# A change to a kernel

A Trainium2 kernel in Tile for eight cores. Each change is traced through the code before it is run; then its result is given, and at the end why.

## The inputs

From the reference program:

~~~python
kernel_name = 'mk_flamingo_gated_d1_seqx_r4_7ec5dc'
~~~

The reference program's inputs, by name, type and shape, before any split over the cores:

~~~text
x: bfloat16 [32, 112, 256]
ctx_512: bfloat16 [32, 375, 128]
g_xattn: bfloat16 [1]
g_ffn: bfloat16 [1]
L0_xattn_Wq: bfloat16 [256, 256]
L0_xattn_bq: bfloat16 [256]
L0_xattn_Wk: bfloat16 [128, 256]
L0_xattn_bk: bfloat16 [256]
L0_xattn_Wv: bfloat16 [128, 256]
L0_xattn_bv: bfloat16 [256]
L0_xattn_Wo: bfloat16 [256, 256]
L0_xattn_bo: bfloat16 [256]
L0_ffn_Wg: bfloat16 [256, 8]
L0_ffn_W1: bfloat16 [8, 256, 1024]
L0_ffn_b1: bfloat16 [8, 1024]
L0_ffn_W2: bfloat16 [8, 1024, 256]
L0_ffn_b2: bfloat16 [8, 256]
~~~

## The kernel

This version passes the check below.

~~~python
import numpy as np
import ml_dtypes
import concourse.bass as bass
from concourse import mybir
from concourse.libnrt import CoreAddress, get_dma_mask_from_physical, logical_to_physical_core_id
dt = mybir.dt
AF = mybir.ActivationFunctionType
ALU = mybir.AluOpType
AX = mybir.AxisListType
BF, F32 = dt.bfloat16, dt.float32
ALL = ("core_a", "core_b", "hbm")
NB, LQ, LK, DM, DI, NH, DK = 4, 112, 375, 256, 128, 16, 16
KC = 125
NTOK, CAP, FF = 3584, 896, 1024
ROUNDS = 4
BIG = 8192.0
def input_shard_spec():
    return {
        "x": (ALL, None, None),
        "ctx_512": (ALL, None, None),
        "L0_ffn_W1": (ALL, None, None),
        "L0_ffn_b1": (ALL, None),
        "L0_ffn_W2": (ALL, None, None),
        "L0_ffn_b2": (ALL, None),
    }
def _tables():
    p = np.arange(128)
    bf = np.zeros((128, 704), np.float32)
    bf[:, 0:128] = np.eye(128)
    bf[:, 128:256] = np.arange(128)[None, :]
    bf[:, 256:384] = 1.0
    bf[:, 384:512] = -1.0 * (p[:, None] >= p[None, :])
    bf[:, 512:528] = -0.5 * ((p[:, None] % 16) == np.arange(16)[None, :])
    bf[:, 528:556] = np.arange(28)[None, :]
    bf[:, 576:592] = (p[:, None] % 16) == np.arange(16)[None, :]
    f = np.zeros((128, 160), np.float32)
    f[:, 0:128] = np.eye(128)
    f[:, 128] = p
    f[:, 129:136] = p[:, None] + 128.0 * np.arange(7)[None, :] + BIG + 0.5
    for k in range(ROUNDS):
        w = 2.0 / 33.0 ** (k + 1)
        f[:, 136 + 2 * k : 138 + 2 * k] = w
        f[:, 144 + 2 * k] = (p % 16 + 1) * w
        f[:, 145 + 2 * k] = (p % 16 + 17) * w
    for m in range(4):
        bf[:, 608 + m] = (p // 16) % 4 == m
    return bf.astype(ml_dtypes.bfloat16), f
def kernel(tc, ins, outs):
    nc = tc.nc
    v, a, g, t, sp = nc.vector, nc.scalar, nc.gpsimd, nc.tensor, nc.sync
    tb_np, tf_np = _tables()
    tb_d = nc.inline_tensor(tb_np, name="tabb")
    tf_d = nc.inline_tensor(tf_np, name="tabf")
    Hall = nc.dram_tensor("h_all", [NTOK, DM], BF)
    Dd = nc.dram_tensor("d_own", [NTOK, DM], BF)
    Hv = Hall[:, :].rearrange("(b r p) f -> r p b f", b=NB, r=8)
    Dv = Dd[:, :].rearrange("(b s p) f -> s p b f", b=NB, s=8)
    RG = [list(range(8))]
    with tc.sbuf_pool(name="sb", bufs=1) as sb, tc.psum_pool(name="ps", bufs=1) as ps:
        def S(shape, dtype, name, bufs=1):
            return sb.tile(shape, dtype, name=name, tag=name, bufs=bufs)
        def W(shape, dtype, name):
            return ps.tile(shape, dtype, name=name, tag="w", bufs=3)
        def W2(shape, dtype, name):
            return ps.tile(shape, dtype, name=name, tag="po", bufs=1)
        x_sb = S([LQ, NB, DM], BF, "x_sb")
        ctx = S([KC, 12, DI], BF, "ctx")
        wk = S([128, DM], BF, "wk")
        wv = S([128, DM], BF, "wv")
        wq = S([128, 2, DM], BF, "wq")
        wo = S([128, 2, DM], BF, "wo")
        tb = S([128, 704], BF, "tb")
        tf = S([128, 160], F32, "tf")
        wg = S([128, 2, 8], BF, "wg")
        bqc = S([128, 2], BF, "bqc")
        bvc = S([128, 2], BF, "bvc")
        bor = S([1, DM], BF, "bor")
        gg = S([128, 2], BF, "gg")
        w1 = S([128, 2, FF], BF, "w1")
        w2 = S([128, 8, DM], BF, "w2")
        b1c = S([128, 8], BF, "b1c")
        b2b = S([128, DM], BF, "b2b")
        zt = S([128, 1792], BF, "zt")
        vpad = S([KC, 12, NH, 32], BF, "vpad")
        eps = S([LQ, 1], F32, "eps")
        half = S([LQ, 1], F32, "half")
        phalf = S([128, 1], F32, "phalf")
        ctx_v = ins["ctx_512"][:, :, :].rearrange("b (c p) d -> p (b c) d", p=KC)
        x_v = ins["x"][:, :, :].rearrange("b p d -> p b d")
        sp.dma_start(x_sb[:, 0:1, :], x_v[:, 0:1, :])
        a.dma_start(ctx[:, 0:3, :], ctx_v[:, 0:3, :])
        sp.dma_start(tb[:, 0:128], tb_d[:, 0:128])
        a.dma_start(tb[:, 608:612], tb_d[:, 608:612])
        a.dma_start(wk[:], ins["L0_xattn_Wk"][:, :])
        a.dma_start(ctx[:, 3:12, :], ctx_v[:, 3:12, :])
        sp.dma_start(wq[:], ins["L0_xattn_Wq"][:, :].rearrange("(c p) n -> p c n", p=128))
        g.dma_start(bqc[:], ins["L0_xattn_bq"][:].rearrange("(c p) -> p c", p=128))
        sp.dma_start(tf[:], tf_d[:, :])
        sp.dma_start(x_sb[:, 1:4, :], x_v[:, 1:4, :])
        sp.dma_start(wv[:], ins["L0_xattn_Wv"][:, :])
        sp.dma_start(bvc[:], ins["L0_xattn_bv"][:].rearrange("(c p) -> p c", p=128))
        sp.dma_start(wo[:], ins["L0_xattn_Wo"][:, :].rearrange("(c p) n -> p c n", p=128))
        sp.dma_start(bor[:], ins["L0_xattn_bo"][:].rearrange("(o n) -> o n", o=1))
        sp.dma_start(gg[:, 0:1], ins["g_xattn"][:].rearrange("(o n) -> o n", o=1).broadcast_to([128, 1]))
        sp.dma_start(gg[:, 1:2], ins["g_ffn"][:].rearrange("(o n) -> o n", o=1).broadcast_to([128, 1]))
        sp.dma_start(tb[:, 128:608], tb_d[:, 128:608])
        sp.dma_start(wg[:], ins["L0_ffn_Wg"][:, :].rearrange("(c p) n -> p c n", p=128))
        ident, iota128 = tb[:, 0:128], tb[:, 128:256]
        onesm, ntri = tb[:, 256:384], tb[:, 384:512]
        maska, iota28 = tb[:, 512:528], tb[:, 528:556]
        maskj = tb[:, 576:592]
        identf = tf[:, 0:128]
        fin = S([LQ, NB, 8, DM], BF, "fin")
        L = S([128, NB, LQ], F32, "L")
        Lr = S([128, NB * LQ], F32, "Lr")
        Rcv = S([LQ, NB, 8, DM], BF, "Rcv")
        wu = S([128, 512], BF, "wu")
        v.memset(wu[:], 0.5)
        cm = tc.collective(replica_groups=RG, shared_outs=[Hall[:, :], Lr[:], Rcv[:], fin[:]], sems=13)
        with cm as cc:
            s_h, s_l, s_d, s_f = cc.sems[0:4], cc.sems[4], cc.sems[5:9], cc.sems[9:13]
            xn = S([LQ, NB, DM], BF, "xn")
            xnT = S([128, 2, NB, LQ], BF, "xnT")
            qp = S([128, 2, 4, NB, LQ], BF, "qp")
            q0 = S([128, 2, NB, LQ], BF, "q0")
            bq2 = S([128, 2], F32, "bq2")
            bqm = S([128, 4], F32, "bqm")
            msk = S([128, 4], F32, "msk")
            ctxT = S([128, 12, KC], BF, "ctxT")
            kT = S([128, 2, 12, KC], BF, "kT")
            x1 = S([LQ, NB, DM], F32, "x1")
            hrow = S([LQ, NB, DM], BF, "hrow")
            hT = S([128, 2, NB, LQ], BF, "hT")
            rca = S([LQ, NB, NH], F32, "rca")
            rok = S([LQ, NB, NH], BF, "rok")
            rbad = S([1, NB * NH], BF, "rbad")
            flagf = S([1, 1], F32, "flagf")
            flag = S([1, 1], dt.int32, "flag")
            bo2 = S([1, DM], BF, "bo2")
            bo3 = S([LQ, DM], F32, "bo3")
            xb = S([LQ, NB, DM], F32, "xb")
            ones1 = onesm[0:1, 0:128]
            wgr = S([128, 2, 8, 16], BF, "wgr")
            tg = S([128, 2], F32, "tg")
            b12 = S([128, 8], F32, "b12")
            wgc = S([128, 2, 1], BF, "wgc")
            wgs = S([128, 1], BF, "wgs")
            rr = S([128, 1], F32, "rr")
            lo = S([128, 1], F32, "lo")
            tabk = S([128, 32, 32], BF, "tabk")
            stp = S([128, ROUNDS, 2], F32, "stp")
            jst = S([128, ROUNDS, 2], F32, "jst")
            def stats_v(src):
                st = S([LQ, 6], F32, "lnst", 4)
                mv = S([LQ, 2], F32, "lnmv", 4)
                v.bn_stats(st[:], src)
                v.bn_aggr(mv[:], st[:])
                return mv
            def stats_a(mv):
                rs = S([LQ, 1], F32, "lnrs", 4)
                a.activation(rs[:], mv[:, 1:2], AF.Ln, bias=eps[:])
                a.activation(rs[:], rs[:], AF.Exp, scale=-0.5)
                return mv, rs
            def stats_g(mv):
                rs = S([LQ, 1], F32, "lnrs", 4)
                g.tensor_scalar(rs[:], mv[:, 1:2], 1e-5, None, ALU.add)
                g.tensor_tensor(rs[:], rs[:], half[:], ALU.pow)
                return mv, rs
            def lnapply(eng, src, dst, mr):
                eng.tensor_scalar(dst, src, mr[0][:, 0:1], mr[1][:], ALU.subtract, ALU.mult)
            def x_tr(b):
                pt = W([128, 2, LQ], BF, "ptx")
                for c in range(2):
                    t.transpose(pt[:, c, :], xn[:, b, 128 * c : 128 * c + 128], ident[:LQ, :LQ])
                v.tensor_copy(xnT[:, :, b, :], pt[:])
            def q_mm(b0, b1, hh, eng):
                n = (b1 - b0) * LQ
                pq = W([128, n], F32, "pq")
                for c in range(2):
                    t.matmul(pq[:], wq[:, c, 128 * hh : 128 * hh + 128], xnT[:, c, b0:b1].rearrange("p b i -> p (b i)"), start=c == 0, stop=c == 1)
                dst = q0[:, hh, b0:b1].rearrange("p b i -> p (b i)")
                if eng is a:
                    a.activation(dst, pq[:], AF.Identity, bias=bq2[:, hh : hh + 1])
                else:
                    v.tensor_scalar(dst, pq[:], bq2[:, hh : hh + 1], None, ALU.add)
            def q_mask(b0, b1, hh, eng=g):
                n = b1 - b0
                eng.tensor_tensor(
                    qp[:, hh, :, b0:b1].rearrange("p m b i -> p m (b i)"),
                    q0[:, hh, b0:b1].rearrange("p b i -> p (b i)").unsqueeze(1).broadcast_to([128, 4, n * LQ]),
                    tb[:, 608:612].unsqueeze(2).broadcast_to([128, 4, n * LQ]),
                    ALU.mult,
                )
            def warm(k, n=256, late=False):
                wt = W([128, 512], F32, "wt") if late else ps.tile([128, 512], F32, name="wt", tag="st", bufs=2)
                for _ in range(k):
                    t.matmul(wt[:, 0:n], wu[:, 0:128], wu[:, 0:n], start=True, stop=True)
            def ctx_tr(b, eng):
                pt = W([128, 3, 128], BF, "ptc")
                for c in range(3):
                    t.transpose(pt[:, c, :KC], ctx[:, 3 * b + c, :], ident[:KC, :KC])
                if eng is a:
                    a.activation(ctxT[:, 3 * b : 3 * b + 3, :], pt[:, :, :KC], AF.Copy)
                else:
                    v.tensor_copy(ctxT[:, 3 * b : 3 * b + 3, :], pt[:, :, :KC])
            def k_proj(b, hh, eng):
                pk = W([128, 3 * KC], F32, "pk")
                t.matmul(pk[:], wk[:, 128 * hh : 128 * hh + 128], ctxT[:, 3 * b : 3 * b + 3, :].rearrange("p c k -> p (c k)"), start=True, stop=True)
                dst = kT[:, hh, 3 * b : 3 * b + 3, :].rearrange("p c k -> p (c k)")
                if eng is a:
                    a.activation(dst, pk[:], AF.Copy)
                else:
                    v.tensor_copy(dst, pk[:])
            pks = {}
            def k_mm(b, hh):
                pk = W([128, 3 * KC], F32, "pk")
                t.matmul(pk[:], wk[:, 128 * hh : 128 * hh + 128], ctxT[:, 3 * b : 3 * b + 3, :].rearrange("p c k -> p (c k)"), start=True, stop=True)
                pks[b, hh] = pk
            def k_ev(b, hh):
                a.activation(kT[:, hh, 3 * b : 3 * b + 3, :].rearrange("p c k -> p (c k)"), pks[b, hh][:], AF.Copy)
            def v_proj(b, c):
                pv = W([KC, DM], F32, "pv")
                t.matmul(pv[:], ctxT[:, 3 * b + c, :], wv[:], start=True, stop=True)
                v.tensor_copy(vpad[:, 3 * b + c, :, 0:DK], pv[:].rearrange("p (h d) -> p h d", h=NH))
            sts, pTs, pos_ = {}, {}, {}
            def scores(s):
                b, c, hh = s // 6, s % 6 // 2, s % 2
                st = ps.tile([KC, 2, 512], F32, name="st", tag="st", bufs=2)
                sts[s] = st
                for j in range(2):
                    r0 = 64 * j
                    t.matmul(
                        st[:, j, 0:448].rearrange("p (a i) -> p a i", a=4),
                        kT[r0 : r0 + 64, hh, 3 * b + c, :],
                        qp[r0 : r0 + 64, hh, :, b, :],
                        start=True,
                        stop=True,
                        tile_position=(r0, 0),
                    )
            def expo(s):
                pT = S([KC, 2, 448], BF, "pT", 4)
                pTs[s] = pT
                a.activation(pT[:], sts[s][:, :, 0:448], AF.Exp, scale=0.25)
            def pv_mm(s):
                b, c, hh = s // 6, s % 6 // 2, s % 2
                if s % 6 == 0:
                    pos_[b] = W2([128, 4, LQ], F32, "po")
                po = pos_[b]
                for jj in range(2):
                    G = 2 * hh + jj
                    for j in range(4):
                        t.matmul(
                            po[32 * j : 32 * j + 32, G, :],
                            vpad[:, 3 * b + c, 4 * G + j, :],
                            pTs[s][:, jj, 112 * j : 112 * j + 112],
                            start=s % 6 == 0 and jj == 0,
                            stop=s % 6 == 5 and jj == 1,
                            tile_position=(0, 32 * j),
                        )
            fs = {}
            def f_oT(b):
                oT = S([128, 4, LQ], BF, "oT", 2)
                if b == NB - 1:
                    a.activation(oT[:, 2:4], pos_[b][:, 2:4], AF.Copy)
                    v.tensor_copy(oT[:, 0:2], pos_[b][:, 0:2])
                else:
                    v.tensor_copy(oT[:], pos_[b][:])
                fs[b, "oT"] = oT
            def f_at(b):
                oT = fs[b, "oT"]
                pn = W([LQ, 4, 4, 32], BF, "pn")
                for G in range(4):
                    t.transpose(pn[:, G].rearrange("p j d -> p (j d)"), oT[:, G, :], ident)
                rc = rca[:, b, :]
                pn2 = pn[:].rearrange("p g j d -> p (g j) d")
                v.reciprocal(rc, pn2[:, :, DK])
                at = S([LQ, NH, DK], BF, "at", 2)
                v.tensor_tensor(at[:], pn2[:, :, 0:DK], rc.unsqueeze(2).broadcast_to([LQ, NH, DK]), ALU.mult)
                fs[b, "at"] = at[:]
                if b == NB - 1:
                    rcl = S([LQ, NB, NH], F32, "rcl")
                    v.tensor_scalar(rcl[:], rca[:], 1e-20, 1e20, ALU.max, ALU.min)
                    v.tensor_tensor(rok[:], rcl[:], rca[:], ALU.is_equal)
            def f_flag():
                pfl = W([128, NB * NH], F32, "pfl")
                t.matmul(pfl[:], onesm[:LQ, :], rok[:].rearrange("p b h -> p (b h)"), start=True, stop=True)
                v.tensor_scalar(rbad[:], pfl[0:1, :], LQ - 0.5, 0.0, ALU.is_lt, ALU.add, accum_out=flagf[:])
                v.tensor_copy(flag[:], flagf[:])
            def f_aT(b):
                at = fs[b, "at"]
                pa = W([128, 2, LQ], BF, "pa")
                for c in range(2):
                    t.transpose(pa[:, c, :], at.rearrange("p h d -> p (h d)")[:, 128 * c : 128 * c + 128], ident[:LQ, :LQ])
                aT = S([128, 2, LQ], BF, "aT", 2)
                v.tensor_copy(aT[:], pa[:])
                fs[b, "aT"] = aT
            def f_x1(b):
                aT = fs[b, "aT"]
                py = W([LQ, DM], F32, "py")
                for c in range(2):
                    t.matmul(py[:], aT[:, c, :], wo[:, c, :], start=c == 0, stop=c == 1)
                v.scalar_tensor_tensor(x1[:, b, :], py[:], tg[:LQ, 0:1], xb[:, b, :], ALU.mult, ALU.add)
            def f_st(b):
                mv = stats_v(x1[:, b, :])
                fs[b, "mr"] = (stats_a if b >= NB - 2 else stats_g)(mv)
            def f_ln(b):
                lnapply(v, x1[:, b, :], hrow[:, b, :], fs[b, "mr"])
            def f_hT(b):
                ph = W([128, 2, LQ], BF, "ph")
                for c in range(2):
                    t.transpose(ph[:, c, :], hrow[:, b, 128 * c : 128 * c + 128], ident[:LQ, :LQ])
                v.tensor_copy(hT[:, :, b, :], ph[:])
            def f_L(b):
                pl = W([128, LQ], F32, "pl")
                for c in range(2):
                    t.matmul(pl[:], wgr[:, c].rearrange("p e j -> p (e j)"), hT[:, c, b, :], start=c == 0, stop=c == 1)
                v.tensor_copy(L[:, b, :], pl[:])
            def tg1():
                v.tensor_scalar(tg[:], gg[:], 2.0, 60.0, ALU.mult, ALU.min)
            def tg2():
                a.activation(tg[:], tg[:], AF.Exp)
                v.tensor_scalar(tg[:], tg[:], 1.0, None, ALU.add)
                v.reciprocal(tg[:], tg[:])
                v.tensor_scalar(tg[:], tg[:], -2.0, 1.0, ALU.mult, ALU.add)
            def bo3f():
                pb = W([LQ, DM], F32, "pb3")
                for c in range(2):
                    t.matmul(pb[:], bvc[:, c : c + 1].broadcast_to([128, LQ]), wo[:, c, :], start=c == 0, stop=False)
                t.matmul(pb[:], ones1[:, :LQ], bor[:], start=False, stop=True)
                v.tensor_scalar(bo3[:], pb[:], tg[:LQ, 0:1], None, ALU.mult)
            def xbf(b):
                g.tensor_tensor(xb[:, b], x_sb[:, b, :], bo3[:], ALU.add)
            def tabf():
                g.tensor_copy(tabk[:], iota128[:, 0:32].unsqueeze(2).broadcast_to([128, 32, 32]))
            def misc2a():
                pid = g.partition_id()
                g.tensor_copy(wgc[:], wg[:, :, bass.ds(pid, 1)])
                wg2 = S([128, 2], F32, "wg2")
                g.tensor_tensor(wg2[:], wgc[:].rearrange("p c o -> p (c o)"), wgc[:].rearrange("p c o -> p (c o)"), ALU.mult)
                g.tensor_tensor(wgs[:], wg2[:, 0:1], wg2[:, 1:2], ALU.add)
            def misc2b():
                pw = W([128, 1], F32, "pw")
                t.matmul(pw[:], onesm, wgs[:], start=True, stop=True)
                v.tensor_scalar(rr[:], pw[:], 1e-20, 16.3 * 16.3, ALU.add, ALU.mult)
                g.tensor_tensor(rr[:], rr[:], phalf[:], ALU.pow)
                g.tensor_scalar(lo[:], rr[:], -1.0, None, ALU.mult)
                g.tensor_scalar(stp[:].rearrange("p k t -> p (k t)"), tf[:, 136:144], rr[:], None, ALU.mult)
                g.tensor_scalar(jst[:].rearrange("p k t -> p (k t)"), tf[:, 144:152], rr[:], None, ALU.mult)
            ET = mybir.EngineType
            with tc.manual_schedule(engines={ET.PE, ET.Activation, ET.DVE, ET.Pool}):
                g.memset(eps[:], 1e-5)
                g.memset(half[:], -0.5)
                g.memset(phalf[:], 0.5)
                g.memset(zt[:], 0.0)
                g.memset(vpad[:, 3:12, :, DK:32], 0.0)
                a.preload_act_table_set("natural_log_exp_and_others")
                v.memset(vpad[:, 0:3], 0.0)
                v.memset(vpad[:, 0:3, :, DK : DK + 1], 1.0)
                warm(7, 512)
                v.tensor_copy(bq2[:], bqc[:])
                g.tensor_copy(msk[:], tb[:, 608:612])
                g.tensor_tensor(bqm[:], bqc[:, 1:2].broadcast_to([128, 4]), tb[:, 608:612], ALU.mult)
                mrs = [stats_a(stats_v(x_sb[:, 0, :]))]
                ctx_tr(0, a)
                warm(1)
                lnapply(v, x_sb[:, 0, :], xn[:, 0, :], mrs[0])
                x_tr(0)
                k_proj(0, 0, a)
                warm(2)
                q_mm(0, 1, 0, v)
                pq = W([128, LQ], F32, "pq")
                for c in range(2):
                    t.matmul(pq[:], wq[:, c, 128:256], xnT[:, c, 0, :], start=c == 0, stop=c == 1)
                q_mask(0, 1, 0, v)
                k_proj(0, 1, v)
                warm(3)
                for m in range(4):
                    a.activation(qp[:, 1, m, 0], pq[:], AF.Identity, bias=bqm[:, m : m + 1], scale=msk[:, m : m + 1])
                mrs.append(stats_g(stats_v(x_sb[:, 1, :])))
                g.memset(vpad[:, 3:12, :, DK : DK + 1], 1.0)
                ctx_tr(1, v)
                warm(4)
                scores(0)
                v_proj(0, 0)
                lnapply(v, x_sb[:, 1, :], xn[:, 1, :], mrs[1])
                scores(1)
                F = [[] for _ in range(34)]
                def at_slot(slot, fn, *args):
                    F[slot].append(lambda: fn(*args))
                def st_x(b):
                    mrs.append(stats_g(stats_v(x_sb[:, b, :])))
                def ln_x(b):
                    lnapply(g, x_sb[:, b, :], xn[:, b, :], mrs[b])
                def wgrf():
                    g.tensor_copy(wgr[:], wg[:].unsqueeze(3).broadcast_to([128, 2, 8, 16]))
                def b12f():
                    g.tensor_copy(b12[:], b1c[:])
                plan = [
                    (0, st_x, 2), (0, x_tr, 1), (0, warm, 2, 256, True),
                    (1, v_proj, 0, 1), (1, warm, 2, 256, True), (1, st_x, 3), (1, tg1),
                    (2, q_mm, 1, 2, 0, v), (2, q_mm, 1, 2, 1, v), (2, q_mask, 1, 2, 1), (2, q_mask, 1, 2, 0, v),
                    (3, k_proj, 1, 0, v), (3, k_mm, 1, 1), (3, v_proj, 0, 2), (3, ln_x, 2), (3, tg2),
                    (4, k_ev, 1, 1), (4, ctx_tr, 2, v), (4, ln_x, 3),
                    (5, v_proj, 1, 0), (5, bo3f), (5, xbf, 0),
                    (6, f_oT, 0), (6, x_tr, 2),
                    (7, v_proj, 1, 1),
                    (8, f_at, 0), (8, q_mm, 2, 3, 0, v), (8, q_mm, 2, 3, 1, v), (8, q_mask, 2, 3, 0), (8, q_mask, 2, 3, 1),
                    (9, v_proj, 1, 2), (9, k_proj, 2, 0, v), (9, k_mm, 2, 1),
                    (10, k_ev, 2, 1), (10, f_aT, 0), (10, x_tr, 3), (10, ctx_tr, 3, v), (10, wgrf), (10, xbf, 1),
                    (11, f_x1, 0), (11, v_proj, 2, 0),
                    (12, f_oT, 1), (12, q_mm, 3, 4, 0, v), (12, q_mask, 3, 4, 0),
                    (13, v_proj, 2, 1), (13, f_st, 0), (13, xbf, 2),
                    (14, f_at, 1), (14, q_mm, 3, 4, 1, v), (14, q_mask, 3, 4, 1),
                    (15, v_proj, 2, 2), (15, k_proj, 3, 0, v), (15, k_mm, 3, 1), (15, misc2a),
                    (16, k_ev, 3, 1), (16, f_aT, 1), (16, f_ln, 0), (16, xbf, 3),
                    (17, f_x1, 1), (17, v_proj, 3, 0), (17, f_hT, 0), (17, tabf), (17, b12f),
                    (18, f_oT, 2), (18, f_L, 0),
                    (19, v_proj, 3, 1), (19, f_st, 1),
                    (20, f_at, 2), (20, misc2b),
                    (21, f_aT, 2), (21, v_proj, 3, 2), (21, f_ln, 1),
                    (22, f_x1, 2), (22, f_hT, 1),
                    (23, f_st, 2), (23, f_L, 1),
                    (24, warm, 3, 256, True), (24, f_oT, 3),
                    (25, f_at, 3), (25, warm, 5, 256, True), (25, f_ln, 2),
                    (27, f_aT, 3), (27, f_flag), (27, warm, 2, 256, True), (27, f_hT, 2),
                    (28, f_x1, 3), (28, f_st, 3), (28, f_L, 2), (28, warm, 12, 256, True),
                    (29, f_ln, 3), (30, f_hT, 3), (30, warm, 2, 256, True), (30, f_L, 3), (30, warm, 12, 256, True),
                ]
                for slot, fn, *args in plan:
                    at_slot(slot, fn, *args)
                for s in range(34):
                    if s < 24:
                        expo(s)
                    if s >= 1 and s + 1 < 24:
                        scores(s + 1)
                    if s % 2 == 0 and 2 <= s <= 24:
                        pv_mm(s - 2)
                        pv_mm(s - 1)
                    for f in F[s]:
                        f()
                    if s == 7:
                        for i in range(4):
                            sp.dma_start(Dd[896 * i : 896 * (i + 1), :].rearrange("(p r) f -> p (r f)", p=128), zt[:])
                        sp.dma_start(b1c[:], ins["L0_ffn_b1"][0, :].rearrange("(c p) -> p c", p=128))
                        sp.dma_start(w1[:], ins["L0_ffn_W1"][0, :, :].rearrange("(c p) n -> p c n", p=128))
                        sp.dma_start(w2[:], ins["L0_ffn_W2"][0, :, :].rearrange("(c p) n -> p c n", p=128))
                        sp.dma_start(b2b[:], ins["L0_ffn_b2"][:, :].broadcast_to([128, DM]))
            redo = nc.values_load(flag[:], min_val=0, max_val=NB * NH)
            with tc.If(redo > 0):
                ata = S([LQ, NB, NH, DK], BF, "ata")
                kTv = kT[:].rearrange("p h (b c) k -> p h b (c k)", c=3)
                qpv = qp[:].rearrange("p h m b i -> p (h m) b i")
                vpv = vpad[:].rearrange("p (b c) h d -> p b c h d", c=3)
                with tc.For_i(0, NB, 1) as ib:
                    qs = S([128, 8, LQ], BF, "qs")
                    ks = S([128, 2, 3 * KC], BF, "ks")
                    vs = S([KC, 3, NH, DK], BF, "vs")
                    v.tensor_copy(qs[:], qpv[:, :, bass.ds(ib, 1), :].rearrange("p s b i -> p s (b i)"))
                    v.tensor_copy(ks[:], kTv[:, :, bass.ds(ib, 1), :].rearrange("p h b k -> p h (b k)"))
                    for c in range(3):
                        v.tensor_copy(vs[:, c], vpv[:, bass.ds(ib, 1), c, :, 0:DK].rearrange("p b h d -> p (b h) d"))
                    for h in range(NH):
                        G, m = h // 4, h % 4
                        hh, r0 = G // 2, 64 * (G % 2)
                        sc = W([LQ, 3 * KC], F32, "sc")
                        t.matmul(sc[:], qs[r0 : r0 + 64, 4 * hh + m, :], ks[r0 : r0 + 64, hh, :], start=True, stop=True, tile_position=(r0, 0))
                        mx = S([LQ, 1], F32, "mx", 2)
                        v.tensor_reduce(mx[:], sc[:], AX.X, ALU.max)
                        v.tensor_scalar(mx[:], mx[:], -0.25, None, ALU.mult)
                        pr_ = S([LQ, 3 * KC], BF, "prow", 2)
                        dn = S([LQ, 1], F32, "dn", 2)
                        a.activation(pr_[:], sc[:], AF.Exp, bias=mx[:], scale=0.25, accum_out=dn[:])
                        pst = W([KC, 3, 128], BF, "pst")
                        for c in range(3):
                            t.transpose(pst[:, c, :LQ], pr_[:, KC * c : KC * c + KC], ident[:LQ, :LQ])
                        prt = S([KC, 3, LQ], BF, "prt", 2)
                        v.tensor_copy(prt[:], pst[:, :, :LQ])
                        pov = W2([LQ, DK], F32, "pov")
                        for c in range(3):
                            t.matmul(pov[:], prt[:, c, :], vs[:, c, h, :], start=c == 0, stop=c == 2)
                        v.reciprocal(dn[:], dn[:])
                        v.tensor_scalar(ata[:, bass.ds(ib, 1), h, :].rearrange("p b d -> p (b d)"), pov[:], dn[:], None, ALU.mult)
                for b in range(NB):
                    fs[b, "at"] = ata[:, b]
                    f_aT(b)
                    f_x1(b)
                    f_st(b)
                    f_ln(b)
                    f_hT(b)
                    f_L(b)
            il = cc.remote_dma_broadcast_einops(Lr[:], L[:].rearrange("p b i -> p (b i)"), remote_sem=s_l, rearrange="R (S p) f -> S (R p) f")
            i_h = [cc.remote_dma_broadcast_einops(Hv[:, :, b], hrow[:, b], remote_sem=s_h[b], repeat="R p f -> S R p f", exact_deps=True) for b in range(NB)]
            cc.wait_inc(s_l, il, acquire=[Lr[:]])
            for b in range(NB):
                cc.wait_inc(s_h[b], i_h[b], acquire=[Hall[:, :]])
            junk = S([128, 448], BF, "junk")
            junk2 = S([128, 448], BF, "junk2")
            j32 = S([128, 32], BF, "j32")
            LT = S([LQ, 32], F32, "LT")
            lp = nc.allow_low_precision("partial counts of at most 224 are exact in bf16")
            lp.__enter__()
            def wrm(k, n=512):
                wt = W([128, 512], F32, "wt")
                for _ in range(k):
                    t.matmul(wt[:, 0:n], wu[:, 0:128], wu[:, 0:n], start=True, stop=True)
            with tc.manual_schedule(engines={ET.PE, ET.Activation, ET.DVE, ET.Pool}):
                thr = S([128, 2], F32, "thr", 2)
                v.tensor_scalar(thr[:], jst[:, 0], lo[:], None, ALU.add)
                plt = W([LQ, NB, 128], F32, "plt")
                for b in range(NB):
                    t.transpose(plt[:, b, :], Lr[:, b * LQ : b * LQ + LQ], identf)
                wrm(5, 256)
                for k in range(ROUNDS):
                    cnt = S([128, 2], BF, "cnt", 2)
                    v.tensor_scalar(junk[:], Lr[:], thr[:, 0:1], -224.0, ALU.is_ge, ALU.add, accum_out=cnt[:, 0:1])
                    a.activation(junk2[:], Lr[:], AF.Sign, bias=thr[:, 1:2], scale=-1.0, accum_out=cnt[:, 1:2])
                    pc = W2([128, 32], F32, "pc")
                    t.matmul(pc[:, 16:32], cnt[:, 1:2].broadcast_to([128, 128]), maska, start=True, stop=True)
                    t.matmul(pc[:, 0:16], cnt[:, 0:1].broadcast_to([128, 128]), maskj, start=True, stop=True)
                    wrm(6, 256)
                    if k + 1 < ROUNDS:
                        base = S([128, 2], F32, "base", 2)
                        v.tensor_scalar(base[:], jst[:, k + 1], lo[:], None, ALU.add)
                    if k == 1:
                        v.tensor_copy(LT[:].rearrange("p (b r) -> p b r", b=NB), plt[:].rearrange("p b (r j) -> p b r j", r=8)[:, :, :, 0])
                    m = S([128, 1], F32, "m", 2)
                    v.tensor_scalar(j32[:], pc[:], -896.0, 0.0, ALU.is_ge, ALU.add, accum_out=m[:])
                    if k + 1 < ROUNDS:
                        thr = S([128, 2], F32, "thr", 2)
                        v.scalar_tensor_tensor(thr[:], stp[:, k], m[:], base[:], ALU.mult, ALU.add)
                    lo2 = S([128, 1], F32, "lo2", 2)
                    v.scalar_tensor_tensor(lo2[:], m[:], stp[:, k, 0:1], lo[:], ALU.mult, ALU.add)
                    lo = lo2
                mk = S([LQ, 32], BF, "mk")
                v.tensor_scalar(mk[:], LT[:], lo[:LQ], None, ALU.is_ge)
                px = W2([128, 2, 32], F32, "px")
                t.matmul(px[:, 0, :], onesm[:LQ, :], mk[:], start=True, stop=True)
                t.matmul(px[:LQ, 1, :], ntri[:LQ, :LQ], mk[:], start=True, stop=True)
                incl = S([128, 32], F32, "incl")
                v.tensor_tensor_scan(incl[:], onesm[:, 0:32], px[:, 0, :], BIG, ALU.mult, ALU.add)
                pos = S([LQ, 32], F32, "pos")
                v.tensor_tensor(pos[:], px[:LQ, 1, :], incl[:LQ], ALU.add)
                posi = S([LQ, 32], dt.int32, "posi")
                v.scalar_tensor_tensor(posi[:], mk[:], -BIG, pos[:], ALU.mult, ALU.add)
                loi = S([LQ, 32], dt.int32, "loi")
                hii = S([LQ, 32], dt.int32, "hii")
                v.tensor_scalar(hii[:], posi[:], 5, None, ALU.logical_shift_right)
                v.tensor_scalar(loi[:], posi[:], 31, None, ALU.bitwise_and)
                hib = S([LQ, 32], BF, "hib")
                lob = S([LQ, 32], BF, "lob")
                v.tensor_copy(hib[:], hii[:])
                v.tensor_copy(lob[:], loi[:])
                A = [S([LQ, 32, 16], BF, f"A{h}") for h in range(2)]
                Bh = [S([LQ, 28, 16], BF, f"Bh{h}") for h in range(2)]
                Bi = [S([LQ, 28, 16], BF, f"Bi{h}") for h in range(2)]
                pi = W2([128, 7], F32, "pi")
                wrm(6)
                for h in range(2):
                    n0, n1 = 16 * h, 16 * h + 16
                    v.tensor_tensor(Bh[h][:], hib[:, n0:n1].unsqueeze(1).broadcast_to([LQ, 28, 16]), tabk[:LQ, 0:28, n0:n1], ALU.is_equal)
                    a.activation(Bi[h][:].rearrange("p n k -> p (n k)"), Bh[h][:].rearrange("p n k -> p (n k)"), AF.Copy, scale=tf[:LQ, 128:129])
                    v.tensor_tensor(A[h][:], lob[:, n0:n1].unsqueeze(1).broadcast_to([LQ, 32, 16]), tabk[:LQ, :, n0:n1], ALU.is_equal)
                    for n in range(16):
                        for q in range(4):
                            t.matmul(
                                pi[32 * q : 32 * q + 32, :],
                                A[h][:, :, n],
                                Bi[h][:, :, n].rearrange("p (k q) -> p q k", q=4)[:, q, :],
                                start=n0 + n == 0,
                                stop=n0 + n == 31,
                                tile_position=(0, 32 * q),
                            )
                wrm(16, 256)
                cmp = S([128, 7, 32], BF, "cmp")
                v.tensor_tensor(cmp[:], tf[:, 129:136].unsqueeze(2).broadcast_to([128, 7, 32]), incl[:].unsqueeze(1).broadcast_to([128, 7, 32]), ALU.is_ge)
                cix = S([128, 7], F32, "cix")
                v.tensor_reduce(cix[:], cmp[:], AX.X, ALU.add)
                v.tensor_scalar(cix[:], cix[:], 112.0, None, ALU.mult)
                idx = S([128, 7], dt.uint32, "idx")
                v.tensor_tensor(idx[:], pi[:], cix[:], ALU.add)
                a.preload_act_table(AF.Gelu)
            lp.__exit__(None, None, None)
            yg = S([128, 7, DM], BF, "yg")
            for k in range(7):
                g.indirect_dma_start(yg[:, k, :], None, Hall[:, :], bass.IndirectOffsetOnAxis(ap=idx[:, k : k + 1], axis=0))
            xT = S([128, 2, CAP], BF, "xT")
            gt = S([128, 7], F32, "gt")
            b2g = S([128, 7, DM], F32, "b2g")
            groups = [(0, 1), (1, 3), (3, 5), (5, 7)]
            scat = []
            hids = {}
            def w1_prep(gi):
                k0, k1 = groups[gi]
                pt = W([128, 2, 2, 128], BF, "ptg")
                for k in range(k0, k1):
                    for c in range(2):
                        t.transpose(pt[:, c, k - k0, :], yg[:, k, 128 * c : 128 * c + 128], ident)
                v.tensor_copy(xT[:, :, 128 * k0 : 128 * k1].rearrange("p c (k n) -> p c k n", n=128), pt[:, :, 0 : k1 - k0, :])
                hids[gi] = S([128, 8, 256], BF, "hid", 2)
            def gate_mm(gi):
                k0, k1 = groups[gi]
                pg = W2([128, 4], F32, "pg")
                for k in range(k0, k1):
                    for c in range(2):
                        t.matmul(pg[:, k - k0 : k - k0 + 1], xT[:, c, 128 * k : 128 * k + 128], wgc[:, c, :], start=c == 0, stop=c == 1)
                v.tensor_copy(gt[:, k0:k1], pg[:, 0 : k1 - k0])
            def w1_block(gi, f2):
                k0, k1 = groups[gi]
                N = 128 * (k1 - k0)
                pf = ps.tile([128, 2, 512], F32, name="pf", tag="st", bufs=2)
                for ff in range(2):
                    f = 2 * f2 + ff
                    for c in range(2):
                        t.matmul(pf[:, ff, 0:N], w1[:, c, 128 * f : 128 * f + 128], xT[:, c, 128 * k0 : 128 * k1], start=c == 0, stop=c == 1)
                for ff in range(2):
                    f = 2 * f2 + ff
                    a.activation(hids[gi][:, f, 0:N], pf[:, ff, 0:N], AF.Gelu, bias=b12[:, f : f + 1])
            def gate(gi):
                k0, k1 = groups[gi]
                a.activation(gt[:, k0:k1], gt[:, k0:k1], AF.Tanh, scale=0.5)
                v.tensor_scalar(gt[:, k0:k1], gt[:, k0:k1], 0.5, 0.5, ALU.mult, ALU.add)
                v.tensor_scalar(gt[:, k0:k1], gt[:, k0:k1], tg[:, 1:2], None, ALU.mult)
                for k in range(k0, k1):
                    v.tensor_scalar(b2g[:, k, :], b2b[:], gt[:, k : k + 1], None, ALU.mult)
            pys = {}
            def w2_part(gi, k, f0, f1):
                k0, k1 = groups[gi]
                if f0 == 0:
                    pys[k] = W([128, DM], F32, "py2")
                py = pys[k]
                for f in range(f0, f1):
                    t.matmul(py[:], hids[gi][:, f, 128 * (k - k0) : 128 * (k - k0) + 128], w2[:, f, :], start=f == 0, stop=f == 7)
                if f1 == 8:
                    ys = S([128, DM], BF, "ys", 4)
                    v.scalar_tensor_tensor(ys[:], py[:], gt[:, k : k + 1], b2g[:, k, :], ALU.mult, ALU.add)
                    sc = g.indirect_dma_start(Dd[:, :], bass.IndirectOffsetOnAxis(ap=idx[:, k : k + 1], axis=0), ys[:], None)
                    for o in scat:
                        tc.declare_no_dep(sc.ins, o.ins, reason="scatter rows are disjoint")
                    scat.append(sc)
            with tc.manual_schedule(engines={ET.PE, ET.Activation, ET.DVE, ET.Pool}):
                w1_prep(0)
                wrm(4, 256)
                cuts = [[0, 0, 0, 0, 0], [0, 1, 2, 3, 4], [0, 2, 4, 6, 8], [0, 1, 3, 5, 8]]
                for gi in range(len(groups)):
                    parts = []
                    if gi:
                        for k in range(*groups[gi - 1]):
                            parts += [(gi - 1, k, 2 * q, 2 * q + 2) for q in range(4)]
                    for f2 in range(4):
                        w1_block(gi, f2)
                        if f2 == 0:
                            gate_mm(gi)
                        if f2 == 1:
                            gate(gi)
                        for pt_ in parts[cuts[gi][f2] : cuts[gi][f2 + 1]]:
                            w2_part(*pt_)
                        if gi == 0:
                            wrm(2, 256)
                        if f2 == (3 if gi == 0 else 2) and gi + 1 < len(groups):
                            w1_prep(gi + 1)
                for k in range(*groups[-1]):
                    for f in range(0, 8, 2):
                        w2_part(len(groups) - 1, k, f, f + 2)
                wrm(14)
            for b in range(NB):
                i3 = cc.remote_dma_broadcast_einops(Rcv[:, b], Dv[:, :, b], remote_sem=s_d[b], rearrange="R S p f -> S p R f")
                cc.wait_inc(s_d[b], i3, acquire=[Rcv[:, b]])
            res = S([LQ, NB, DM], BF, "res")
            for b in range(NB):
                pr = W([LQ, DM], F32, "pr")
                for r in range(8):
                    t.matmul(pr[:], ident[:LQ, :LQ], Rcv[:, b, r, :], start=r == 0, stop=r == 7)
                v.tensor_tensor(res[:, b, :], pr[:], x1[:, b, :], ALU.add)
            ov = outs[0][:, :, :].rearrange("(r b) p f -> p b r f", r=8)
            for arm in tc.SwitchCoreId([ET.Pool, ET.SP], n=256):
                rank = arm.logical % 8
                base = arm.logical - rank
                phys = [logical_to_physical_core_id(base + r, arm.node_id_4) for r in range(8)]
                to = CoreAddress.from_physical(phys[0])
                masks = [get_dma_mask_from_physical(q, phys[0]) for q in phys]
                for b in range(NB):
                    cc.remote_dma(fin[:, b, rank, :], res[:, b, :], remote_sem=s_f[b], pid=to.pnc, routing_id=to.rid, dma_engine_mask=masks[rank])
                if rank == 0:
                    for b in range(NB):
                        cc.wait_inc(s_f[b], sum(m.bit_count() for m in masks), acquire=[fin[:, b]])
                        sp.dma_start(ov[:, b], fin[:, b])
~~~

## The check

Each version is built for the chip and then run in the instruction-level simulator with its race detector on. The run must end, and the outputs must be finite and agree with the reference within bounds. A version can fail by a data race, a semaphore race, a deadlock, NaN or inf, wrong values, a read of memory that it has not written, or a refusal by the build. The simulator fills memory that was never written with NaN and refuses most reads of bytes that still belong to an earlier tile. Tile gives a tile its slot at its first write; tiles of one tag take their slots in the order in which the code first writes them, while other ready work may be reordered; a deadlock over slots is found when the kernel is built.

## Change 1, to the kernel above

~~~diff
--- before.py
+++ after.py
@@ -116,9 +116,9 @@
         Rcv = S([LQ, NB, 8, DM], BF, "Rcv")
         wu = S([128, 512], BF, "wu")
         v.memset(wu[:], 0.5)
-        cm = tc.collective(replica_groups=RG, shared_outs=[Hall[:, :], Lr[:], Rcv[:], fin[:]], sems=13)
+        cm = tc.collective(replica_groups=RG, shared_outs=[Hall[:, :], Lr[:], Rcv[:], fin[:]], sems=14)
         with cm as cc:
-            s_h, s_l, s_d, s_f = cc.sems[0:4], cc.sems[4], cc.sems[5:9], cc.sems[9:13]
+            s_h, s_l, s_d, s_f, s_x = cc.sems[0:4], cc.sems[4], cc.sems[5:9], cc.sems[9:13], cc.sems[13]
             xn = S([LQ, NB, DM], BF, "xn")
             xnT = S([128, 2, NB, LQ], BF, "xnT")
             qp = S([128, 2, 4, NB, LQ], BF, "qp")
@@ -294,11 +294,20 @@
                 aT = S([128, 2, LQ], BF, "aT", 2)
                 v.tensor_copy(aT[:], pa[:])
                 fs[b, "aT"] = aT
-            def f_x1(b):
+            def f_py(b, py=None):
                 aT = fs[b, "aT"]
-                py = W([LQ, DM], F32, "py")
+                if b == NB - 1 and py is None:
+                    py = ps.tile([LQ, DM], F32, name="py3", tag="st", bufs=2)
+                elif py is None:
+                    py = W([LQ, DM], F32, "py")
                 for c in range(2):
                     t.matmul(py[:], aT[:, c, :], wo[:, c, :], start=c == 0, stop=c == 1)
+                fs[b, "py"] = py
+            def f_x1(b):
+                f_py(b)
+                f_x1e(b)
+            def f_x1e(b):
+                py = fs[b, "py"]
                 v.scalar_tensor_tensor(x1[:, b, :], py[:], tg[:LQ, 0:1], xb[:, b, :], ALU.mult, ALU.add)
             def f_st(b):
                 mv = stats_v(x1[:, b, :])
@@ -423,8 +432,7 @@
                     (24, warm, 3, 256, True), (24, f_oT, 3),
                     (25, f_at, 3), (25, warm, 5, 256, True), (25, f_ln, 2),
                     (27, f_aT, 3), (27, f_flag), (27, warm, 2, 256, True), (27, f_hT, 2),
-                    (28, f_x1, 3), (28, f_st, 3), (28, f_L, 2), (28, warm, 12, 256, True),
-                    (29, f_ln, 3), (30, f_hT, 3), (30, warm, 2, 256, True), (30, f_L, 3), (30, warm, 12, 256, True),
+                    (28, f_py, 3), (28, f_L, 2), (28, warm, 2, 256, True),
                 ]
                 for slot, fn, *args in plan:
                     at_slot(slot, fn, *args)
@@ -480,7 +488,11 @@
                             t.matmul(pov[:], prt[:, c, :], vs[:, c, h, :], start=c == 0, stop=c == 2)
                         v.reciprocal(dn[:], dn[:])
                         v.tensor_scalar(ata[:, bass.ds(ib, 1), h, :].rearrange("p b d -> p (b d)"), pov[:], dn[:], None, ALU.mult)
-                for b in range(NB):
+                py3 = fs[3, "py"]
+                fs[3, "at"] = ata[:, 3]
+                f_aT(3)
+                f_py(3, py3)
+                for b in range(3):
                     fs[b, "at"] = ata[:, b]
                     f_aT(b)
                     f_x1(b)
@@ -488,6 +500,15 @@
                     f_ln(b)
                     f_hT(b)
                     f_L(b)
+            with tc.manual_schedule(engines={ET.PE, ET.Activation, ET.DVE, ET.Pool}):
+                f_x1e(3)
+                f_st(3)
+                warm(10, 256, True)
+                f_ln(3)
+                f_hT(3)
+                warm(2, 256, True)
+                f_L(3)
+                warm(12, 256, True)
             il = cc.remote_dma_broadcast_einops(Lr[:], L[:].rearrange("p b i -> p (b i)"), remote_sem=s_l, rearrange="R (S p) f -> S (R p) f")
             i_h = [cc.remote_dma_broadcast_einops(Hv[:, :, b], hrow[:, b], remote_sem=s_h[b], repeat="R p f -> S R p f", exact_deps=True) for b in range(NB)]
             cc.wait_inc(s_l, il, acquire=[Lr[:]])
@@ -661,7 +682,7 @@
                 for k in range(*groups[-1]):
                     for f in range(0, 8, 2):
                         w2_part(len(groups) - 1, k, f, f + 2)
-                wrm(14)
+                wrm(20)
             for b in range(NB):
                 i3 = cc.remote_dma_broadcast_einops(Rcv[:, b], Dv[:, :, b], remote_sem=s_d[b], rearrange="R S p f -> S p R f")
                 cc.wait_inc(s_d[b], i3, acquire=[Rcv[:, b]])
@@ -679,7 +700,8 @@
                 to = CoreAddress.from_physical(phys[0])
                 masks = [get_dma_mask_from_physical(q, phys[0]) for q in phys]
                 for b in range(NB):
-                    cc.remote_dma(fin[:, b, rank, :], res[:, b, :], remote_sem=s_f[b], pid=to.pnc, routing_id=to.rid, dma_engine_mask=masks[rank])
+                    cc.remote_dma(fin[:, b, rank, :], res[:, b, :], remote_sem=s_f[b], pid=to.pnc, routing_id=to.rid, dma_engine_mask=masks[rank], local_sem=s_x)
+                cc.wait_inc(s_x, NB * masks[rank].bit_count(), acquire_for_writing=[res[:]], block_collective=True)
                 if rank == 0:
                     for b in range(NB):
                         cc.wait_inc(s_f[b], sum(m.bit_count() for m in masks), acquire=[fin[:, b]])
~~~

### Trace

1. Hunks in order.
- `sems=14` and `s_x = cc.sems[13]`: one more collective semaphore.
- `f_x1` is split into `f_py` (matmuls into PSUM) and `f_x1e` (the vector evacuation). For b == 3 the tile is `py3`, tag "st", bufs 2. For other b it stays in tag "w".
- Plan: slot 28 keeps `f_py 3`, `f_L 2` and a warm of 2. `f_x1`, `f_st`, `f_ln`, `f_hT` and `f_L` of b = 3 leave the plan.
- `tc.If` body: batch 3 gets `f_aT(3)` and `f_py(3, py3)`. The loop covers b = 0..2.
- New manual block after the If: evacuation, statistics, norm, transpose and logits of batch 3, with warms.
- `wrm(14)` becomes `wrm(20)`.
- Tail: `local_sem=s_x` on four sends, then one `wait_inc` on `s_x` in each arm.

2. Semaphore slices: 0:4, 4, 5:9, 9:13 and 13. Index 13 is the last of 14, so no name overlaps another. Whether 14 fit the collective's allocation is not printed. The Trainium skill's overview gives 256 hardware semaphores per NeuronCore, so one more is small growth.

3. PSUM space. Tag "w" has 3 slots of one bank: `plt`, [112, 4, 128] F32, is 2048 bytes. Tag "po" has 1 bank. Tag "st" holds [125, 2, 512] F32, 4096 bytes or 2 banks, times 2 slots. The sum is 3 + 1 + 4 = 8 banks. `py3` is [112, 256] F32, 1024 bytes, smaller than the "st" maximum. The total remains 8 banks, and each matmul output of 256 columns stays within one bank.

4. Can `py3` get its slot? First writes in tag "st" run: early warms, scores(0) to scores(23), `py3`, and later `pf`. scores(23) is issued at s = 22. expo(22) runs at s = 22 and expo(23) at s = 23, each the reader that frees its tile. At slot 28 both slots have been drained, and `py3` takes the one left by st 22. The late warms pass `True`, so they use "w" and not "st". The first `pf` comes long after `f_x1e(3)`, and two slots exist. No cycle arises here.

5. Does anything overwrite `py3` between slot 28 and the evacuation? Besides `py3` itself, through `f_py(3, py3)`, code in between writes `pl` and `wt` (tag "w"), and in the If `sc`, `pst`, `pa`, `py`, `ph`, `pl` (tag "w") and `pov` (tag "po"). None is tag "st". The release of `py3` must follow its last accessor, `f_x1e(3)`, so its two banks remain its own.

6. Does batch 3 read the right `py3` on both branches? With redo == 0, `py3` holds attention from slot 27's `f_aT 3`. With redo > 0, `py3 = fs[3, "py"]` names the tile, `fs[3, "at"] = ata[:, 3]` supplies the redone rows, and `f_py(3, py3)` passes a tile that is not None, so no new tile is made. Its first matmul has `start=c == 0`. The skill's PSUM page says such a matmul clears the bank's bits over the written quadrants and overwrites, so the old sum is not added. `fs[3, "py"]` is reassigned the same object, which suits both branches although Python traces the If body unconditionally.

7. Could a Python dictionary entry set within the If leak out to a stale tile? After the If, `f_x1e(3)` reads `fs[3, "py"]`, the outer tile. `f_st(3)` sets `fs[3, "mr"]` itself before `f_ln(3)` reads it. `f_hT(3)` and `f_L(3)` read `hrow` and `hT` directly. Entries left by b = 0..2 and `fs[3, "aT"]` are not read again. The leak is closed by `f_py(3, py3)`, which stores the same outer tile in `fs[3, "py"]` again.

8. Batches 0, 1, 2: `f_x1(b)` calls `f_py(b)` with py None and b != 3, takes W, does two matmuls, then `f_x1e(b)`. This is the old sequence. For b = 2 the plan keeps `f_x1` at 22, `f_st` at 23, `f_ln` at 25, `f_hT` at 27 and `f_L` at 28. All of its products exist before the broadcasts.

9. Are all of `x1[:, 3]`, `hrow[:, 3]` and `L[:, 3]` written before use? The new block runs `f_x1e(3)` to `f_L(3)` ahead of `il` and `i_h[3]` in program order, and Tile tracks these tiles. The result add reads `x1[:, b, :]` at the end. The operands `xb[:, 3]` (slot 16), `tg` (slot 3) and `wgr` (slot 10) were written earlier. `f_x1e` has one PSUM tensor input (`py`) and one SBUF tensor (`xb`), legal for VectorE.

10. Order in the new manual block. PE: warm 10, transposes, warm 2, logits matmuls, warm 12. DVE: x1e, bn_stats, bn_aggr, norm, hT copy, L copy. ACT: Ln then Exp. The transposes wait for `f_ln(3)`, which waits for ACT, which waits for DVE's earlier statistics; none waits back on a later PE instruction. "w" needs `wt`, `ph`, `wt`, `pl`, `wt`: five tiles through three slots, each warm freed after its matmuls and each of the others by a DVE copy that follows it at once. Ln and Exp are both in the preloaded set, which the skill's activation page names as `natural_log_exp_and_others`. No deadlock is visible.

11. `wrm(20)`: six more matmuls into one unread tile from `wu`, memset at the top. They are same-engine overwrites in a live slot; nothing reads them.

12. Tail counts. For `s_f[b]` rank 0 waits for the sum of bit counts over ranks, so one send adds `masks[rank].bit_count()` at the receiver. If the local completion counts engines likewise, four sends give 4 × bit_count, the value awaited: with 2 engines, 8; with 16, 64. Could a partial set meet the wait, as with two DMAs sharing a semaphore? The skill's DMA page warns that an intermediate count does not identify which DMA landed. Here the wait takes the full total of all sends on `s_x`, so no subset reaches it.

13. Could that wait hang? It follows all four sends in its arm. Their sources are `res`, already written, and their destination `fin` on rank 0 needs no action from rank 0 between. Rank 0 issues its sends before waiting on `s_x`, then on `s_f`. No core's local wait depends on another core's wait. `res` is not rewritten afterwards. How `acquire_for_writing` and `block_collective` act, and how far a local semaphore counts, is not printed; both keywords fit the purpose of waiting for source reads.

14. Weighing. PSUM, slot order, branch values and dataflow all close. The riskiest new access is the read of `py3` across the If, closed by `f_py(3, py3)` with `start=c == 0` and by tag "st" having no other writer before `pf`. The residual doubt lies in the unseen handling of `s_x`, as a build refusal or semaphore complaint. The forecast is a pass.

Verdict before the run: it passes the check (chance of passing: 79 in 100).

### Result

The version passed the check.

## Why change 1 passed

A near version deadlocked:

~~~text
concourse.bass_interp.DeadlockException: Deadlock detected!
Tile sc_929 (needed by I-909, BassTileLoopBlock from kernel.py::459) is waiting for a slot of tag 'w' of pool 'ps' (bufs=3); only 1 of that tag's slots is held (by py_882), but this control-flow block can't start until as many are free as its body uses.
If the tiles on a line above must be live at the same time, raise bufs= for their tag or give some of them another tag.
Core 0 deadlocked waiting for tile slot sc_929 (space=PSUM, bytes=262144, tag=Some("w_ps_98")) in instruction I-909
[cut]
~~~

From that version to this one:

~~~diff
--- before.py
+++ after.py
@@ -297,5 +297,8 @@
             def f_py(b, py=None):
                 aT = fs[b, "aT"]
-                py = W([LQ, DM], F32, "py") if py is None else py
+                if b == NB - 1 and py is None:
+                    py = ps.tile([LQ, DM], F32, name="py3", tag="st", bufs=2)
+                elif py is None:
+                    py = W([LQ, DM], F32, "py")
                 for c in range(2):
                     t.matmul(py[:], aT[:, c, :], wo[:, c, :], start=c == 0, stop=c == 1)
~~~

The easiest place to break was carrying batch 3's projection in PSUM across the `tc.If`. `f_py(3)` writes it at slot 28, and `f_x1e(3)` reads it after the If, so its slot stays held throughout.

The near version took that tile from `W`, tag "w", bufs 3. Inside the If, the `tc.For_i` body draws `sc` and `pst` from "w" for each of 16 heads. The message states the deciding rule: the block "can't start until as many are free as its body uses". It reports one slot held, by `py_882`, so two of three were free. The block refused with two free and the tag has three, so the body counts for all three: its 32 `sc` and `pst` tiles go through every slot. `py_882` could be released only after a read behind the block, so the wait could not end.

Here `ps.tile([LQ, DM], F32, name="py3", tag="st", bufs=2)` moves the tile to a tag from which no line in the If draws a new tile; the PSUM tiles drawn there are "w" or "po". The earlier "st" tiles are drained by `expo(22)` and `expo(23)`, and `pf` comes after the read. The redo branch refills the same tile through `f_py(3, py3)`, whose first matmul has `start=c == 0`, so either branch leaves a complete sum.

On a chip. No chip run of this version is shown, and a pass in the simulator leaves that open.

The trace in hindsight. The forecast was right. Steps 4 to 6 decided it: the "st" slot is available, nothing in the If takes that tag, and both branches fill the same tile. The tracing is partial, however: step 5 asked only whether the tile could be overwritten, and step 4 only about `py3` getting its own slot. Neither asked how many "w" slots the loop block needs free before it starts, which is the risk the near version met. Steps 12 and 13 rested on unprinted handling of `s_x`. The result settles that the build accepts `local_sem`, `acquire_for_writing` and `block_collective`, and that the awaited total raises no race or hang in the simulator. Step 2's doubt about 14 semaphores is settled too.

To carry over. When a tile is made to live across an If or loop block, check whether that block's body draws from the same tag: per the message, the block starts only once as many slots are free as its body uses.
